# A change to a kernel

A Trainium2 kernel in Tile for eight cores. Each change is traced through the code before it is run; then its result is given, and at the end why.

## The inputs

From the reference program:

~~~python
kernel_name = 'mk_seq_preln_d1_jaxref_r8_8ba3ef'
~~~

The reference program's inputs, by name, type and shape, before any split over the cores:

~~~text
L0_attn_x: bfloat16 [4, 1024, 128]
L0_attn_Wq: bfloat16 [128, 128]
L0_attn_bq: bfloat16 [128]
L0_attn_Wk: bfloat16 [128, 128]
L0_attn_bk: bfloat16 [128]
L0_attn_Wv: bfloat16 [128, 128]
L0_attn_bv: bfloat16 [128]
L0_attn_Wo: bfloat16 [128, 128]
L0_attn_bo: bfloat16 [128]
L0_ffn_Wg: bfloat16 [128, 8]
L0_ffn_Ws1: bfloat16 [128, 256]
L0_ffn_Ws3: bfloat16 [128, 256]
L0_ffn_Ws2: bfloat16 [256, 128]
L0_ffn_We1: bfloat16 [8, 128, 256]
L0_ffn_We3: bfloat16 [8, 128, 256]
L0_ffn_We2: bfloat16 [8, 256, 128]
~~~

## The kernel

This version passes the check below.

~~~python
from contextlib import ExitStack
import ml_dtypes
import numpy as np
from concourse import bass, mybir
BF = mybir.dt.bfloat16
FH = mybir.dt.float16
F32 = mybir.dt.float32
ACT = mybir.ActivationFunctionType
ALU = mybir.AluOpType
ENG = mybir.EngineType
EPS = 1e-5
H, NS = 16, 4
MASKED = -60000.0
SCALE = 1.0 / float(np.sqrt(8.0))
def input_shard_spec():
    return {"L0_attn_x": (("core_a", "core_b"), None, None)}
def kernel(tc, ins, outs):
    nc = tc.nc
    out = outs[0]
    x = ins["L0_attn_x"]
    pid = nc.partition_id()
    par = nc.snap(pid & 1)
    k = np.arange(128)[:, None]
    i = np.arange(64)[None, :]
    masks = np.stack([np.where(k <= 2 * i + p, 0.0, MASKED) for p in range(2)], 0).astype(np.float16)
    mask_d = nc.inline_tensor(masks, name="causal_masks")
    hm = np.zeros((128, H, 128), np.float16)
    for h in range(H):
        hm[8 * h : 8 * h + 8, h, :] = 1.0
    hm_d = nc.inline_tensor(hm, name="head_masks")
    eyes = np.stack([np.eye(128, dtype=ml_dtypes.bfloat16).view(np.float16), np.eye(128, dtype=np.float16)], 1)
    id_d = nc.inline_tensor(eyes, name="idents_bf_fh")
    sel = np.zeros((8, 8, 128), np.float16)
    for e in range(8):
        sel[e, e, :] = 1.0
    sel_d = nc.inline_tensor(sel, name="expert_sel")
    with ExitStack() as st:
        cp = st.enter_context(tc.sbuf_pool(name="const", bufs=1))
        wk = st.enter_context(tc.sbuf_pool(name="work", bufs=2))
        pp = st.enter_context(tc.sbuf_pool(name="probs", bufs=8))
        sm = st.enter_context(tc.sbuf_pool(name="small", bufs=4))
        ff = st.enter_context(tc.sbuf_pool(name="ffn", bufs=4))
        psS = st.enter_context(tc.psum_pool(name="psS", bufs=2))
        psA = st.enter_context(tc.psum_pool(name="psA", bufs=1))
        psH = st.enter_context(tc.psum_pool(name="psH", bufs=2))
        x_sb = cp.tile([128, 8, 128], BF, name="x_sb")
        xv = x[0].rearrange("(s p) d -> p s d", p=128)
        idents = cp.tile([128, 2, 128], FH, name="idents")
        ident, idh = idents[:, 0, :].bitcast(BF), idents[:, 1, :]
        wraw = cp.tile([128, 4, 128], BF, name="wraw")
        bqk = cp.tile([128, 2], BF, name="bqk")
        hmask = cp.tile([128, H, 128], FH, name="hmask")
        bvo = cp.tile([128, 2, 128], BF, name="bvo")
        cmask = cp.tile([128, 64], FH, name="cmask")
        xq = cp.tile([128, NS, 128], BF, name="xq")
        wg = cp.tile([128, 8], BF, name="wg")
        esel = cp.tile([8, 8, 128], FH, name="esel")
        w1 = cp.tile([128, 9, 256], BF, name="w1")
        w3 = cp.tile([128, 9, 256], BF, name="w3")
        w2 = cp.tile([128, 9, 2, 128], BF, name="w2")
        def attn_in(nm):
            return ins["L0_attn_" + nm]
        def ffn_in(nm):
            return ins["L0_ffn_" + nm]
        nc.sync.dma_start(out=x_sb[:, 0:2, :], in_=xv[:, 0:2, :])
        nc.scalar.dma_start(out=idents[:], in_=id_d[:, :, :])
        nc.sync.dma_start(out=wraw[:, 0, :], in_=attn_in("Wq")[:, :])
        nc.scalar.dma_start(out=wraw[:, 1, :], in_=attn_in("Wk")[:, :])
        nc.sync.dma_start(out=hmask[:, 0:8, :], in_=hm_d[:, 0:8, :])
        nc.gpsimd.dma_start(out=bqk[:, 0:1], in_=attn_in("bq")[:, None])
        nc.gpsimd.dma_start(out=bqk[:, 1:2], in_=attn_in("bk")[:, None])
        nc.gpsimd.dma_start(out=cmask[:], in_=mask_d[bass.ds(par, 1), :, :].rearrange("o k i -> (o k) i"))
        nc.sync.dma_start(out=x_sb[:, 2:4, :], in_=xv[:, 2:4, :])
        nc.sync.dma_start(out=wraw[:, 2, :], in_=attn_in("Wv")[:, :])
        nc.sync.dma_start(out=bvo[:, 0, :], in_=attn_in("bv")[None, :].to_broadcast([128, 128]))
        nc.sync.dma_start(out=hmask[:, 8:16, :], in_=hm_d[:, 8:16, :])
        nc.sync.dma_start(out=x_sb[:, 4:8, :], in_=xv[:, 4:8, :])
        nc.sync.dma_start(out=wraw[:, 3, :], in_=attn_in("Wo")[:, :])
        nc.sync.dma_start(out=bvo[:, 1, :], in_=attn_in("bo")[None, :].to_broadcast([128, 128]))
        nc.gpsimd.dma_start(
            out=xq[:], in_=x[0].rearrange("(j p t) d -> p j t d", p=128, t=2)[:, :, bass.ds(par, 1), :].rearrange("p j t d -> p j (t d)")
        )
        nc.sync.dma_start(out=wg[:], in_=ffn_in("Wg")[:, :])
        nc.sync.dma_start(out=esel[:], in_=sel_d[:, :, :])
        nc.sync.dma_start(out=w1[:, 8, :], in_=ffn_in("Ws1")[:, :])
        nc.sync.dma_start(out=w3[:, 8, :], in_=ffn_in("Ws3")[:, :])
        nc.sync.dma_start(out=w2[:, 8], in_=ffn_in("Ws2").rearrange("(c f) d -> f c d", f=128))
        nc.sync.dma_start(out=w1[:, 0:8, :], in_=ffn_in("We1").rearrange("e d f -> d e f"))
        nc.sync.dma_start(out=w3[:, 0:8, :], in_=ffn_in("We3").rearrange("e d f -> d e f"))
        for c in range(2):
            nc.sync.dma_start(out=w2[:, 0:8, c, :], in_=ffn_in("We2").rearrange("e (c f) d -> c f e d", f=128)[c])
        nhalf = cp.tile([128, 8], F32, name="nhalf")
        vaug = cp.tile([128, 8, H, 9], BF, name="vaug")
        bqkf = cp.tile([128, 2], F32, name="bqkf")
        idf = cp.tile([128, 128], F32, name="idf")
        wT = cp.tile([128, 3, 128], BF, name="wT")
        woT = cp.tile([128, 128], F32, name="woT")
        epst = cp.tile([128, 1], F32, name="epst")
        xn = cp.tile([128, 8, 128], FH, name="xn")
        xT = cp.tile([128, 8, 128], FH, name="xT")
        kT = cp.tile([128, 8, 128], FH, name="kT")
        qm = [cp.tile([128, H, 128], FH, name=f"qm{j}") for j in range(NS)]
        mv = cp.tile([128, 8, 2], F32, name="mv")
        rstd = cp.tile([128, 8], F32, name="rstd")
        xb = cp.tile([128, NS, 128], F32, name="xb")
        osb = [cp.tile([128, 128], BF, name=f"osb{j}") for j in range(NS)]
        every = [cp.tile([128, 8, 128], BF, name=f"every{j}") for j in range(NS)]
        xTq = xT[:].rearrange("p s t -> p (s t)").rearrange("p (j i t) -> p j i t", j=NS, t=2)
        sched = tc.manual_schedule(engines={ENG.PE, ENG.Activation, ENG.DVE, ENG.Pool})
        st.enter_context(sched)
        qs = {}
        def bn(src, mvt):
            stt = sm.tile([128, 6], F32, name="bnst")
            nc.vector.bn_stats(stt[:], src)
            nc.vector.bn_aggr(mvt, stt[:])
        def p_stats(j):
            stt = sm.tile([128, 2, 6], F32, name="bnst2")
            for n in range(2):
                nc.vector.bn_stats(stt[:, n, :], x_sb[:, 2 * j + n, :])
            for n in range(2):
                nc.vector.bn_aggr(mv[:, 2 * j + n, :], stt[:, n, :])
        def p_rstd_pool(j):
            sl = slice(2 * j, 2 * j + 2)
            ve = sm.tile([128, 2], F32, name="ve")
            nc.vector.tensor_scalar_add(ve[:], mv[:, sl, 1], EPS)
            nc.gpsimd.tensor_tensor(rstd[:, sl], ve[:], nhalf[:, 0:2], ALU.pow)
        def p_xn(j, eng):
            for s in (2 * j, 2 * j + 1):
                eng.tensor_scalar(xn[:, s, :], x_sb[:, s, :], mv[:, s, 0:1], rstd[:, s : s + 1], ALU.subtract, ALU.mult)
        def p_xT(j):
            sl = slice(2 * j, 2 * j + 2)
            pt = psH.tile([128, 2, 128], FH, tag="hg", name="pt")
            for s in (2 * j, 2 * j + 1):
                nc.tensor.transpose(pt[:, s - 2 * j, :], xn[:, s, :], idh)
            nc.vector.tensor_copy(xT[:, sl, :], pt[:])
        def p_qk(j):
            sl = slice(2 * j, 2 * j + 2)
            pk = psH.tile([128, 512], F32, tag="hg", name="pk")
            nc.tensor.matmul(pk[:, 0:128], wT[:, 0, :], xTq[:, j, :, bass.ds(par, 1)], start=True, stop=True)
            nc.tensor.matmul(pk[:, 256:512], wT[:, 1, :], xT[:, sl, :], start=True, stop=True)
            q = wk.tile([128, 128], FH, name="q")
            qs[j] = q
            nc.vector.tensor_scalar_add(q[:], pk[:, 0:128], bqkf[:, 0:1])
            kp = pk[:, 256:512].rearrange("p (s t) -> p s t", s=2)
            if j == 0:
                nc.scalar.activation(kT[:, sl, :], kp, ACT.Identity, bias=bqkf[:, 1:2])
            else:
                nc.vector.tensor_scalar_add(kT[:, sl, :], kp, bqkf[:, 1:2])
        def p_qm(j, eng, h0, n):
            eng.tensor_tensor(qm[j][:, h0 : h0 + n, :], qs[j][:].unsqueeze(1).to_broadcast([128, n, 128]), hmask[:, h0 : h0 + n, :], ALU.mult)
        def p_v(j):
            pv_ = psH.tile([128, 2, 128], F32, tag="hg", name="pvp")
            for s in (2 * j, 2 * j + 1):
                nc.tensor.matmul(pv_[:, s - 2 * j, :], xT[:, s, :], wT[:, 2, :], start=True, stop=True)
            for s in (2 * j, 2 * j + 1):
                nc.vector.tensor_tensor(
                    vaug[:, s, :, 0:8],
                    pv_[:, s - 2 * j, :].rearrange("p (h d) -> p h d", h=H),
                    bvo[:, 0, :].rearrange("p (h d) -> p h d", h=H),
                    ALU.add,
                )
        units = []
        for j in range(NS):
            order = [2 * j, 2 * j + 1] + list(range(2 * j))
            for kb in order:
                if kb == 2 * j + 1:
                    units.append((j, kb, list(range(16)), 64))
                else:
                    units.append((j, kb, list(range(8)), 0))
                    units.append((j, kb, list(range(8, 16)), 0))
        n_u = len(units)
        s_tiles, p_tiles, pv_t = {}, {}, {}
        last_of = {j: max(u for u in range(n_u) if units[u][0] == j) for j in range(NS)}
        pv_left = {j: sum(len(un[2]) for un in units if un[0] == j) for j in range(NS)}
        pv_first = {j: True for j in range(NS)}
        def e_qk(u):
            j, kb, heads, c0 = units[u]
            n = len(heads)
            s = psS.tile([128, 1024], F32, tag="S", name="S")
            s_tiles[u] = s
            for g in range(2):
                hs = heads[g * n // 2 : (g + 1) * n // 2]
                m = kb >= 2 * j
                nc.tensor.matmul(
                    s[:, 512 * g : 512 * (g + 1)], kT[:, kb, :], qm[j][:, hs[0] : hs[-1] + 1, c0:128], start=True, stop=not m
                )
                if m:
                    sv = s[:, 512 * g : 512 * (g + 1)].rearrange("p (h q) -> p h q", h=n // 2)[:, :, 0:64]
                    nc.tensor.matmul(sv, idh, cmask[:].unsqueeze(1).to_broadcast([128, n // 2, 64]), start=False, stop=True)
        def e_exp(u):
            j, kb, heads, c0 = units[u]
            n, w = len(heads), 128 - c0
            p = pp.tile([128, n, w], BF, tag="P", name="P")
            p_tiles[u] = p
            nc.scalar.activation(p[:], s_tiles.pop(u)[:].rearrange("p (h q) -> p h q", h=n), ACT.Exp, scale=SCALE)
        def e_pv(u):
            j, kb, heads, c0 = units[u]
            if j not in pv_t:
                pv_t[j] = psA.tile([128, H, 9], F32, tag="pv", name="pv")
            p = p_tiles.pop(u)
            for a, h in enumerate(heads):
                pv_left[j] -= 1
                nc.tensor.matmul(
                    pv_t[j][c0:128, h, :], p[:, a, :], vaug[:, kb, h, :], start=pv_first[j], stop=pv_left[j] == 0, skip_group_check=True
                )
                pv_first[j] = False
        x1s, x2Ts, ys = {}, {}, {}
        def g_post(j):
            pv = pv_t[j]
            rl = sm.tile([128, H], F32, name="rl")
            nc.vector.reciprocal(rl[:], pv[:, :, 8])
            a = wk.tile([128, H, 8], F32, name="a")
            nc.vector.tensor_tensor(a[:], pv[:, :, 0:8], rl[:].unsqueeze(2).to_broadcast([128, H, 8]), ALU.mult)
            yield
            pt = psH.tile([128, 128], F32, tag="hg", name="pat")
            nc.tensor.transpose(pt[:], a[:].rearrange("p h d -> p (h d)"), idf[:])
            aT = wk.tile([128, 128], F32, name="aT")
            nc.vector.tensor_copy(aT[:], pt[:])
            yield
            po = psH.tile([128, 128], F32, tag="hg", name="po")
            nc.tensor.matmul(po[:], aT[:], woT[:], start=True, stop=True)
            x1 = wk.tile([128, 128], F32, name="x1")
            x1s[j] = x1
            nc.vector.tensor_tensor(x1[:], po[:], xb[:, j, :], ALU.add)
            mv2 = sm.tile([128, 2], F32, name="mv2")
            bn(x1[:], mv2[:])
            ve = sm.tile([128, 1], F32, name="ve2")
            nc.vector.tensor_scalar_add(ve[:], mv2[:, 1:2], EPS)
            r2 = sm.tile([128, 1], F32, name="r2")
            nc.gpsimd.tensor_tensor(r2[:], ve[:], nhalf[:, 0:1], ALU.pow)
            yield
            xn2 = wk.tile([128, 128], FH, name="xn2")
            nc.vector.tensor_scalar(xn2[:], x1[:], mv2[:, 0:1], r2[:], ALU.subtract, ALU.mult)
            pt2 = psH.tile([128, 128], FH, tag="hg", name="pt2")
            nc.tensor.transpose(pt2[:], xn2[:], idh)
            x2T = wk.tile([128, 9, 128], FH, name="x2T")
            x2Ts[j] = x2T
            nc.vector.tensor_copy(x2T[:, 8, :], pt2[:])
            yield
        def e_gate(j):
            x2T = x2Ts[j]
            pg = psH.tile([128, 8], F32, tag="hg", name="pg")
            nc.tensor.matmul(pg[:], x2T[:, 8, :], wg[:], start=True, stop=True)
            th = sm.tile([128, 8], F32, name="th")
            nc.scalar.activation(th[:], pg[:], ACT.Tanh, scale=0.5)
            return th
        def e_topk(th):
            g = sm.tile([128, 8], F32, name="g")
            nc.vector.tensor_scalar(g[:], th[:], 0.5, 0.5, ALU.mult, ALU.add)
            m8 = sm.tile([128, 8], F32, name="m8")
            nc.vector.max(m8[:], g[:])
            den = sm.tile([128, 1], F32, name="den")
            nc.vector.memset(m8[:, 2:8], -1.0)
            nc.vector.tensor_tensor(den[:], m8[:, 0:1], m8[:, 1:2], ALU.add)
            rest = sm.tile([128, 8], F32, name="rest")
            nc.vector.match_replace(rest[:], m8[:], g[:], 0.0)
            rden = sm.tile([128, 1], F32, name="rden")
            nc.vector.reciprocal(rden[:], den[:])
            seln = sm.tile([128, 8], F32, name="seln")
            nc.vector.tensor_tensor(seln[:], g[:], rest[:], ALU.subtract)
            wgt = sm.tile([128, 8], FH, name="wgt")
            nc.vector.tensor_scalar(wgt[:], seln[:], rden[:], None, ALU.mult)
            return wgt
        def e_wgt(wgt):
            pwt = psH.tile([8, 128], FH, tag="hg", name="pwt")
            nc.tensor.transpose(pwt[:], wgt[:], idh)
            wgT = sm.tile([8, 128], FH, name="wgT")
            nc.vector.tensor_copy(wgT[:], pwt[:])
            return wgT
        def e_wx(j, wgT, c):
            x2T = x2Ts[j]
            pb = psH.tile([128, 4, 128], F32, tag="hg", name="pb")
            for e in range(4):
                nc.tensor.matmul(pb[:, e, :], esel[:, 4 * c + e, :], wgT[:], start=True, stop=True)
            nc.vector.tensor_tensor(x2T[:, 4 * c : 4 * c + 4, :], pb[:], x2T[:, 8, :].unsqueeze(1).to_broadcast([128, 4, 128]), ALU.mult)
        def g_route(j):
            wgt = e_topk(e_gate(j))
            yield
            wgT = e_wgt(wgt)
            yield
            for c in range(2):
                e_wx(j, wgT, c)
                yield
        pend_w2 = []
        def flush_w2(keep=0):
            while len(pend_w2) > keep:
                pend_w2.pop(0)()
        def mm_h(o, j, e):
            for f in range(2):
                nc.tensor.matmul(o[:, f, :], w1[:, e, 128 * f : 128 * f + 128], x2Ts[j][:, 8, :], start=True, stop=True)
        def mm_g(o, j, e):
            for f in range(2):
                nc.tensor.matmul(o[:, f, :], w3[:, e, 128 * f : 128 * f + 128], x2Ts[j][:, e, :], start=True, stop=True)
        def mm_y(j, b, e):
            for f in range(2):
                nc.tensor.matmul(ys[j][:], b[:, f, :], w2[:, e, f, :], start=(e == 8 and f == 0), stop=(e == 7 and f == 1))
        def g_ffn_unit(j, e):
            if e == 8:
                ys[j] = psA.tile([128, 128], F32, tag="y", name="y")
            hg = psH.tile([128, 2, 2, 128], F32, tag="hg", name="hg")
            mm_h(hg[:, 0], j, e)
            mm_g(hg[:, 1], j, e)
            t = ff.tile([128, 2, 128], BF, name="t")
            nc.scalar.activation(t[:], hg[:, 0], ACT.Tanh, scale=0.5)
            a = ff.tile([128, 2, 128], BF, name="fa")
            nc.vector.scalar_tensor_tensor(a[:], t[:], 1.0, hg[:, 0], ALU.add, ALU.mult)
            b = ff.tile([128, 2, 128], BF, name="fb")
            nc.vector.tensor_tensor(b[:], a[:], hg[:, 1], ALU.mult)
            flush_w2(1)
            pend_w2.append(lambda: mm_y(j, b, e))
            yield
        def e_out(j, k):
            nc.vector.scalar_tensor_tensor(osb[j][:], ys[j][:], k, x1s[j][:], ALU.mult, ALU.add)
        def g_ffn(j):
            for e in (8, 0, 1, 2, 3, 4, 5, 6, 7):
                yield from g_ffn_unit(j, e)
            flush_w2()
            e_out(j, 1.0 / 6.0)
        def last_slot(j):
            for _ in g_post(j):
                pass
            th = e_gate(j)
            ys[j] = psA.tile([128, 128], F32, tag="y", name="y")
            silu, prod = {}, {}
            def e_silu(es, h):
                silu[es] = ff.tile([128, len(es), 2, 128], BF, name="tsilu")
                nc.scalar.activation(silu[es][:], h, ACT.Silu)
            def e_prod(es, g):
                prod[es] = ff.tile([128, len(es), 2, 128], BF, name="tprod")
                nc.vector.tensor_tensor(prod[es][:], silu[es][:], g, ALU.mult)
            def e_y(es):
                for n, e in enumerate(es):
                    mm_y(j, prod[es][:, n], e)
            hg = psH.tile([128, 2, 1, 2, 128], F32, tag="hg", name="hg8")
            mm_h(hg[:, 0, 0], j, 8)
            mm_g(hg[:, 1, 0], j, 8)
            pairs = ((0, 1), (2, 3), (4, 5), (6, 7))
            h_t, g_t = {}, {}
            def e_h(es):
                if es[0] < 4:
                    s = psS.tile([128, 2, 2, 2, 128], F32, tag="S", name="S")
                    h_t[es], g_t[es] = s[:, 0], s[:, 1]
                else:
                    h_t[es] = psA.tile([128, 2, 2, 128], F32, tag="pv", name="h45")[:] if es[0] == 4 else psS.tile([128, 2, 2, 2, 128], F32, tag="S", name="S")[:, 0]
                for n, e in enumerate(es):
                    mm_h(h_t[es][:, n], j, e)
                e_silu(es, h_t[es])
            def e_g(es):
                if es not in g_t:
                    g_t[es] = psH.tile([128, 2, 2, 128], F32, tag="hg", name="g2")[:]
                for n, e in enumerate(es):
                    mm_g(g_t[es][:, n], j, e)
                e_prod(es, g_t[es])
            e_silu((8,), hg[:, 0])
            for es in pairs[:3]:
                e_h(es)
            wgt = e_topk(th)
            e_prod((8,), hg[:, 1])
            wgT = e_wgt(wgt)
            e_wx(j, wgT, 0)
            e_wx(j, wgT, 1)
            e_y((8,))
            for n, es in enumerate(pairs):
                e_g(es)
                if n == 0:
                    e_h(pairs[3])
                if n > 0:
                    e_y(pairs[n - 1])
            e_y(pairs[3])
            e_out(j, 1.0 / 3.0)
        ov = out.rearrange("b (j p t) d -> j p b t d", j=NS, t=2)
        def send(j):
            inc = cc.remote_dma_broadcast_einops(every[j][:], osb[j][:], remote_sem=cc.sems[j], repeat="R p f -> S p R f")
            cc.wait_inc(cc.sems[j], inc, acquire=[every[j][:]])
            nc.sync.dma_start(out=ov[j], in_=every[j][:].rearrange("p (b t) d -> p b t d", t=2))
        cc = st.enter_context(tc.collective(replica_groups=[list(range(8))], shared_outs=[e[:] for e in every], sems=NS))
        warm = cp.tile([128, 512], FH, name="warm")
        nc.vector.memset(warm[:], 0.0)
        nc.vector.memset(epst[:], EPS)
        nc.gpsimd.memset(nhalf[:], -0.5)
        nc.gpsimd.memset(vaug[:, :, :, 8:9], 1.0)
        nc.gpsimd.tensor_copy(idf[:], ident)
        wps = psA.tile([128, 512], F32, tag="y", name="wps")
        def warm_up(n):
            for _ in range(n):
                nc.tensor.matmul(wps[:], warm[:, 0:128], warm[:], start=True, stop=True)
        def p_wT(n):
            pw = psH.tile([128, 128], BF, tag="hg", name="pw")
            nc.tensor.transpose(pw[:], wraw[:, n, :], ident)
            nc.vector.tensor_copy(woT[:] if n == 3 else wT[:, n, :], pw[:])
        warm_up(3)
        p_stats(0)
        sd = sm.tile([128, 2], F32, name="sd")
        nc.scalar.activation(sd[:], mv[:, 0:2, 1], ACT.Sqrt, bias=epst[:])
        nc.vector.reciprocal(rstd[:, 0:2], sd[:])
        pw = psH.tile([128, 2, 128], BF, tag="hg", name="pwqk")
        for n in range(2):
            nc.tensor.transpose(pw[:, n, :], wraw[:, n, :], ident)
        warm_up(1)
        nc.scalar.copy(wT[:, 0:2, :], pw[:])
        nc.scalar.preload_act_table(ACT.Exp)
        p_xn(0, nc.vector)
        nc.vector.tensor_copy(bqkf[:], bqk[:])
        p_xT(0)
        p_stats(1)
        p_rstd_pool(1)
        p_qk(0)
        p_qm(0, nc.vector, 0, 4)
        p_qm(0, nc.vector, 4, 4)
        e_qk(0)
        p_qm(0, nc.vector, 8, 8)
        e_qk(1)
        p_xn(1, nc.vector)
        p_wT(2)
        p_xT(1)
        p_v(0)
        p_qk(1)
        p_qm(1, nc.vector, 0, 4)
        p_qm(1, nc.vector, 4, 4)
        def g_prologue():
            p_stats(2)
            p_rstd_pool(2)
            yield
            p_qm(1, nc.vector, 8, 8)
            p_wT(3)
            yield
            p_v(1)
            p_xn(2, nc.vector)
            nc.gpsimd.tensor_tensor(xb[:], xq[:], bvo[:, 1, :].unsqueeze(1).to_broadcast([128, NS, 128]), ALU.add)
            yield
            p_xT(2)
            p_stats(3)
            p_rstd_pool(3)
            yield
            p_qk(2)
            p_qm(2, nc.gpsimd, 0, 4)
            yield
            p_qm(2, nc.gpsimd, 4, 4)
            p_xn(3, nc.vector)
            p_v(2)
            yield
            p_qm(2, nc.gpsimd, 8, 4)
            p_xT(3)
            yield
            p_qm(2, nc.gpsimd, 12, 4)
            p_qk(3)
            yield
            p_v(3)
            yield
            for g in range(0, H, 4):
                p_qm(3, nc.gpsimd, g, 4)
                yield
        pros, posts, ffns = [g_prologue()], [], []
        def step(queue):
            while queue:
                if next(queue[0], "end") != "end":
                    return True
                queue.pop(0)
            return False
        def g_slot_post(j):
            yield from g_post(j)
            yield from g_route(j)
            ffns.append(g_slot_ffn(j))
        def g_slot_ffn(j):
            yield from g_ffn(j)
            send(j)
        pend_pv = []
        for u in range(n_u):
            e_exp(u)
            if 2 <= u + 1 < n_u:
                e_qk(u + 1)
            pend_pv.append((u + (2 if u < 8 else 1), u))
            step(ffns)
            for dl, v in sorted(pend_pv):
                if dl <= u:
                    e_pv(v)
                    pend_pv.remove((dl, v))
                    if pv_left[units[v][0]] == 0 and units[v][0] < NS - 1:
                        posts.append(g_slot_post(units[v][0]))
                        step(posts)
            step(pros)
            step(posts)
        for dl, v in sorted(pend_pv):
            e_pv(v)
        while step(posts) or step(ffns):
            pass
        nc.scalar.preload_act_table_set("silu_and_others")
        last_slot(NS - 1)
        send(NS - 1)
~~~

## The check

Each version is built for the chip and then run in the instruction-level simulator with its race detector on. The run must end, and the outputs must be finite and agree with the reference within bounds. A version can fail by a data race, a semaphore race, a deadlock, NaN or inf, wrong values, a read of memory that it has not written, or a refusal by the build. The simulator fills memory that was never written with NaN and refuses most reads of bytes that still belong to an earlier tile. Tile gives a tile its slot at its first write; tiles of one tag take their slots in the order in which the code first writes them, while other ready work may be reordered; a deadlock over slots is found when the kernel is built.

## Change 1, to the kernel above

~~~diff
--- before.py
+++ after.py
@@ -42,6 +42,8 @@
         ff = st.enter_context(tc.sbuf_pool(name="ffn", bufs=4))
         psS = st.enter_context(tc.psum_pool(name="psS", bufs=2))
         psA = st.enter_context(tc.psum_pool(name="psA", bufs=1))
+        fb = st.enter_context(tc.sbuf_pool(name="ffnb", bufs=18))
+        tl = st.enter_context(tc.sbuf_pool(name="tail", bufs=10))
         psH = st.enter_context(tc.psum_pool(name="psH", bufs=2))
         x_sb = cp.tile([128, 8, 128], BF, name="x_sb")
         xv = x[0].rearrange("(s p) d -> p s d", p=128)
@@ -67,8 +69,8 @@
         nc.sync.dma_start(out=wraw[:, 0, :], in_=attn_in("Wq")[:, :])
         nc.scalar.dma_start(out=wraw[:, 1, :], in_=attn_in("Wk")[:, :])
         nc.sync.dma_start(out=hmask[:, 0:8, :], in_=hm_d[:, 0:8, :])
-        nc.gpsimd.dma_start(out=bqk[:, 0:1], in_=attn_in("bq")[:, None])
-        nc.gpsimd.dma_start(out=bqk[:, 1:2], in_=attn_in("bk")[:, None])
+        nc.sync.dma_start(out=bqk[:, 0:1], in_=attn_in("bq")[:, None])
+        nc.sync.dma_start(out=bqk[:, 1:2], in_=attn_in("bk")[:, None])
         nc.gpsimd.dma_start(out=cmask[:], in_=mask_d[bass.ds(par, 1), :, :].rearrange("o k i -> (o k) i"))
         nc.sync.dma_start(out=x_sb[:, 2:4, :], in_=xv[:, 2:4, :])
         nc.sync.dma_start(out=wraw[:, 2, :], in_=attn_in("Wv")[:, :])
@@ -127,31 +129,36 @@
         def p_xn(j, eng):
             for s in (2 * j, 2 * j + 1):
                 eng.tensor_scalar(xn[:, s, :], x_sb[:, s, :], mv[:, s, 0:1], rstd[:, s : s + 1], ALU.subtract, ALU.mult)
-        def p_xT(j):
-            sl = slice(2 * j, 2 * j + 2)
+        def p_xT_mm(j):
             pt = psH.tile([128, 2, 128], FH, tag="hg", name="pt")
             for s in (2 * j, 2 * j + 1):
                 nc.tensor.transpose(pt[:, s - 2 * j, :], xn[:, s, :], idh)
-            nc.vector.tensor_copy(xT[:, sl, :], pt[:])
-        def p_qk(j):
-            sl = slice(2 * j, 2 * j + 2)
+            return pt
+        def p_xT_cp(j, pt):
+            nc.vector.tensor_copy(xT[:, 2 * j : 2 * j + 2, :], pt[:])
+        def p_qk_mm(j):
             pk = psH.tile([128, 512], F32, tag="hg", name="pk")
             nc.tensor.matmul(pk[:, 0:128], wT[:, 0, :], xTq[:, j, :, bass.ds(par, 1)], start=True, stop=True)
-            nc.tensor.matmul(pk[:, 256:512], wT[:, 1, :], xT[:, sl, :], start=True, stop=True)
+            nc.tensor.matmul(pk[:, 256:512], wT[:, 1, :], xT[:, 2 * j : 2 * j + 2, :], start=True, stop=True)
+            return pk
+        def p_qk_cp(j, pk):
             q = wk.tile([128, 128], FH, name="q")
             qs[j] = q
             nc.vector.tensor_scalar_add(q[:], pk[:, 0:128], bqkf[:, 0:1])
             kp = pk[:, 256:512].rearrange("p (s t) -> p s t", s=2)
+            kt = kT[:, 2 * j : 2 * j + 2, :]
             if j == 0:
-                nc.scalar.activation(kT[:, sl, :], kp, ACT.Identity, bias=bqkf[:, 1:2])
+                nc.scalar.activation(kt, kp, ACT.Identity, bias=bqkf[:, 1:2])
             else:
-                nc.vector.tensor_scalar_add(kT[:, sl, :], kp, bqkf[:, 1:2])
+                nc.vector.tensor_scalar_add(kt, kp, bqkf[:, 1:2])
         def p_qm(j, eng, h0, n):
             eng.tensor_tensor(qm[j][:, h0 : h0 + n, :], qs[j][:].unsqueeze(1).to_broadcast([128, n, 128]), hmask[:, h0 : h0 + n, :], ALU.mult)
-        def p_v(j):
+        def p_v_mm(j):
             pv_ = psH.tile([128, 2, 128], F32, tag="hg", name="pvp")
             for s in (2 * j, 2 * j + 1):
                 nc.tensor.matmul(pv_[:, s - 2 * j, :], xT[:, s, :], wT[:, 2, :], start=True, stop=True)
+            return pv_
+        def p_v_cp(j, pv_):
             for s in (2 * j, 2 * j + 1):
                 nc.vector.tensor_tensor(
                     vaug[:, s, :, 0:8],
@@ -159,6 +166,12 @@
                     bvo[:, 0, :].rearrange("p (h d) -> p h d", h=H),
                     ALU.add,
                 )
+        def p_wT_mm(n):
+            pw = psH.tile([128, 128], BF, tag="hg", name="pw")
+            nc.tensor.transpose(pw[:], wraw[:, n, :], ident)
+            return pw
+        def p_wT_cp(n, pw):
+            nc.vector.tensor_copy(woT[:] if n == 3 else wT[:, n, :], pw[:])
         units = []
         for j in range(NS):
             order = [2 * j, 2 * j + 1] + list(range(2 * j))
@@ -205,6 +218,8 @@
                 )
                 pv_first[j] = False
         x1s, x2Ts, ys = {}, {}, {}
+        def misc(shape, dt, name):
+            return psA.tile(shape, dt, tag="misc", name=name)
         def g_post(j):
             pv = pv_t[j]
             rl = sm.tile([128, H], F32, name="rl")
@@ -212,13 +227,14 @@
             a = wk.tile([128, H, 8], F32, name="a")
             nc.vector.tensor_tensor(a[:], pv[:, :, 0:8], rl[:].unsqueeze(2).to_broadcast([128, H, 8]), ALU.mult)
             yield
-            pt = psH.tile([128, 128], F32, tag="hg", name="pat")
+            pt = misc([128, 128], F32, "pat")
             nc.tensor.transpose(pt[:], a[:].rearrange("p h d -> p (h d)"), idf[:])
+            yield
             aT = wk.tile([128, 128], F32, name="aT")
             nc.vector.tensor_copy(aT[:], pt[:])
-            yield
-            po = psH.tile([128, 128], F32, tag="hg", name="po")
+            po = misc([128, 128], F32, "po")
             nc.tensor.matmul(po[:], aT[:], woT[:], start=True, stop=True)
+            yield
             x1 = wk.tile([128, 128], F32, name="x1")
             x1s[j] = x1
             nc.vector.tensor_tensor(x1[:], po[:], xb[:, j, :], ALU.add)
@@ -231,18 +247,20 @@
             yield
             xn2 = wk.tile([128, 128], FH, name="xn2")
             nc.vector.tensor_scalar(xn2[:], x1[:], mv2[:, 0:1], r2[:], ALU.subtract, ALU.mult)
-            pt2 = psH.tile([128, 128], FH, tag="hg", name="pt2")
+            pt2 = misc([128, 128], FH, "pt2")
             nc.tensor.transpose(pt2[:], xn2[:], idh)
+            yield
             x2T = wk.tile([128, 9, 128], FH, name="x2T")
             x2Ts[j] = x2T
             nc.vector.tensor_copy(x2T[:, 8, :], pt2[:])
-            yield
+            pg = misc([128, 8], F32, "pg")
+            pgs[j] = pg
+            nc.tensor.matmul(pg[:], x2T[:, 8, :], wg[:], start=True, stop=True)
+            yield
+        pgs = {}
         def e_gate(j):
-            x2T = x2Ts[j]
-            pg = psH.tile([128, 8], F32, tag="hg", name="pg")
-            nc.tensor.matmul(pg[:], x2T[:, 8, :], wg[:], start=True, stop=True)
             th = sm.tile([128, 8], F32, name="th")
-            nc.scalar.activation(th[:], pg[:], ACT.Tanh, scale=0.5)
+            nc.scalar.activation(th[:], pgs[j][:], ACT.Tanh, scale=0.5)
             return th
         def e_topk(th):
             g = sm.tile([128, 8], F32, name="g")
@@ -261,112 +279,145 @@
             wgt = sm.tile([128, 8], FH, name="wgt")
             nc.vector.tensor_scalar(wgt[:], seln[:], rden[:], None, ALU.mult)
             return wgt
-        def e_wgt(wgt):
-            pwt = psH.tile([8, 128], FH, tag="hg", name="pwt")
+        def e_wgt_mm(wgt):
+            pwt = misc([8, 128], FH, "pwt")
             nc.tensor.transpose(pwt[:], wgt[:], idh)
+            return pwt
+        def e_wgt_cp(pwt):
             wgT = sm.tile([8, 128], FH, name="wgT")
             nc.vector.tensor_copy(wgT[:], pwt[:])
             return wgT
-        def e_wx(j, wgT, c):
-            x2T = x2Ts[j]
+        def e_wx_mm(wgT, c):
             pb = psH.tile([128, 4, 128], F32, tag="hg", name="pb")
             for e in range(4):
                 nc.tensor.matmul(pb[:, e, :], esel[:, 4 * c + e, :], wgT[:], start=True, stop=True)
+            return pb
+        def e_wx(j, pb, c):
+            x2T = x2Ts[j]
             nc.vector.tensor_tensor(x2T[:, 4 * c : 4 * c + 4, :], pb[:], x2T[:, 8, :].unsqueeze(1).to_broadcast([128, 4, 128]), ALU.mult)
         def g_route(j):
-            wgt = e_topk(e_gate(j))
-            yield
-            wgT = e_wgt(wgt)
-            yield
-            for c in range(2):
-                e_wx(j, wgT, c)
-                yield
-        pend_w2 = []
-        def flush_w2(keep=0):
-            while len(pend_w2) > keep:
-                pend_w2.pop(0)()
+            th = e_gate(j)
+            yield
+            pwt = e_wgt_mm(e_topk(th))
+            yield
+            wgT = e_wgt_cp(pwt)
+            pb = e_wx_mm(wgT, 0)
+            yield
+            e_wx(j, pb, 0)
+            pb = e_wx_mm(wgT, 1)
+            yield
+            e_wx(j, pb, 1)
         def mm_h(o, j, e):
             for f in range(2):
                 nc.tensor.matmul(o[:, f, :], w1[:, e, 128 * f : 128 * f + 128], x2Ts[j][:, 8, :], start=True, stop=True)
         def mm_g(o, j, e):
             for f in range(2):
                 nc.tensor.matmul(o[:, f, :], w3[:, e, 128 * f : 128 * f + 128], x2Ts[j][:, e, :], start=True, stop=True)
-        def mm_y(j, b, e):
+        def mm_y(j, b, e, first, last):
             for f in range(2):
-                nc.tensor.matmul(ys[j][:], b[:, f, :], w2[:, e, f, :], start=(e == 8 and f == 0), stop=(e == 7 and f == 1))
-        def g_ffn_unit(j, e):
-            if e == 8:
-                ys[j] = psA.tile([128, 128], F32, tag="y", name="y")
+                nc.tensor.matmul(ys[j][:], b[:, f, :], w2[:, e, f, :], start=first and f == 0, stop=last and f == 1)
+        ORDER = (8, 0, 1, 2, 3, 4, 5, 6, 7)
+        prods = {}
+        def f_mm(j, e):
             hg = psH.tile([128, 2, 2, 128], F32, tag="hg", name="hg")
             mm_h(hg[:, 0], j, e)
             mm_g(hg[:, 1], j, e)
+            return hg
+        def f_tanh(hg):
             t = ff.tile([128, 2, 128], BF, name="t")
             nc.scalar.activation(t[:], hg[:, 0], ACT.Tanh, scale=0.5)
+            return t
+        def f_prod(j, e, hg, t):
             a = ff.tile([128, 2, 128], BF, name="fa")
             nc.vector.scalar_tensor_tensor(a[:], t[:], 1.0, hg[:, 0], ALU.add, ALU.mult)
-            b = ff.tile([128, 2, 128], BF, name="fb")
+            b = fb.tile([128, 2, 128], BF, name="fb")
             nc.vector.tensor_tensor(b[:], a[:], hg[:, 1], ALU.mult)
-            flush_w2(1)
-            pend_w2.append(lambda: mm_y(j, b, e))
-            yield
+            prods[j, e] = b[:]
         def e_out(j, k):
             nc.vector.scalar_tensor_tensor(osb[j][:], ys[j][:], k, x1s[j][:], ALU.mult, ALU.add)
-        def g_ffn(j):
-            for e in (8, 0, 1, 2, 3, 4, 5, 6, 7):
-                yield from g_ffn_unit(j, e)
-            flush_w2()
-            e_out(j, 1.0 / 6.0)
-        def last_slot(j):
-            for _ in g_post(j):
-                pass
+        def wide_h(s, j, es):
+            for n, e in enumerate(es):
+                mm_h(s[:, n], j, e)
+        def wide_g(s, j, es):
+            for n, e in enumerate(es):
+                mm_g(s[:, n], j, e)
+        def wide_silu(h, es):
+            a = tl.tile([128, len(es), 2, 128], BF, tag="tsilu", name="tsilu")
+            nc.scalar.activation(a[:], h[:, 0 : len(es)], ACT.Silu)
+            return a
+        def wide_prod(a, g, j, es, k):
+            b = tl.tile([128, len(es), 2, 128], BF, tag="tprod", name="tprod")
+            nc.vector.scalar_tensor_tensor(b[:], a[:], k, g[:, 0 : len(es)], ALU.mult, ALU.mult)
+            for n, e in enumerate(es):
+                prods[j, e] = b[:, n]
+        def wide_tile():
+            s = psS.tile([128, 2, 2, 2, 128], F32, tag="S", name="S")
+            return s[:, 0], s[:, 1]
+        def tail(j, jp, left):
+            jobs = [left[n : n + 2] for n in range(0, len(left), 2)]
+            post = g_post(j)
+            def job(es):
+                h, g = wide_tile()
+                wide_h(h, jp, es)
+                wide_g(g, jp, es)
+                return es, g, wide_silu(h, es)
+            def job_end(es, g, a):
+                wide_prod(a, g, jp, es, 2.0)
+            next(post)
+            live = [job(es) for es in jobs[:2]]
+            next(post)
+            next(post)
+            next(post)
+            for jb in live:
+                job_end(*jb)
+            live = [job(es) for es in jobs[2:]]
+            next(post)
+            for jb in live:
+                job_end(*jb)
+            next(post)
             th = e_gate(j)
-            ys[j] = psA.tile([128, 128], F32, tag="y", name="y")
-            silu, prod = {}, {}
-            def e_silu(es, h):
-                silu[es] = ff.tile([128, len(es), 2, 128], BF, name="tsilu")
-                nc.scalar.activation(silu[es][:], h, ACT.Silu)
-            def e_prod(es, g):
-                prod[es] = ff.tile([128, len(es), 2, 128], BF, name="tprod")
-                nc.vector.tensor_tensor(prod[es][:], silu[es][:], g, ALU.mult)
-            def e_y(es):
-                for n, e in enumerate(es):
-                    mm_y(j, prod[es][:, n], e)
             hg = psH.tile([128, 2, 1, 2, 128], F32, tag="hg", name="hg8")
             mm_h(hg[:, 0, 0], j, 8)
             mm_g(hg[:, 1, 0], j, 8)
-            pairs = ((0, 1), (2, 3), (4, 5), (6, 7))
-            h_t, g_t = {}, {}
-            def e_h(es):
-                if es[0] < 4:
-                    s = psS.tile([128, 2, 2, 2, 128], F32, tag="S", name="S")
-                    h_t[es], g_t[es] = s[:, 0], s[:, 1]
-                else:
-                    h_t[es] = psA.tile([128, 2, 2, 128], F32, tag="pv", name="h45")[:] if es[0] == 4 else psS.tile([128, 2, 2, 2, 128], F32, tag="S", name="S")[:, 0]
-                for n, e in enumerate(es):
-                    mm_h(h_t[es][:, n], j, e)
-                e_silu(es, h_t[es])
-            def e_g(es):
-                if es not in g_t:
-                    g_t[es] = psH.tile([128, 2, 2, 128], F32, tag="hg", name="g2")[:]
-                for n, e in enumerate(es):
-                    mm_g(g_t[es][:, n], j, e)
-                e_prod(es, g_t[es])
-            e_silu((8,), hg[:, 0])
-            for es in pairs[:3]:
-                e_h(es)
+            pairs = [[0, 1], [2, 3], [4, 5], [6, 7]]
+            silu = [None] * 4
+            h_t, g_t = [None] * 4, [None] * 4
+            a8 = wide_silu(hg[:, 0], [8])
+            for n in range(2):
+                h_t[n], g_t[n] = wide_tile()
+                wide_h(h_t[n], j, pairs[n])
+                silu[n] = wide_silu(h_t[n], pairs[n])
+            if jp is not None:
+                ys[jp] = psA.tile([128, 128], F32, tag="pv", name="y_prev")
+                for e in ORDER:
+                    mm_y(jp, prods[jp, e], e, e == 8, e == 7)
             wgt = e_topk(th)
-            e_prod((8,), hg[:, 1])
-            wgT = e_wgt(wgt)
-            e_wx(j, wgT, 0)
-            e_wx(j, wgT, 1)
-            e_y((8,))
-            for n, es in enumerate(pairs):
-                e_g(es)
+            pwt = e_wgt_mm(wgt)
+            e_out(jp, 1.0 / 6.0)
+            send(jp)
+            wide_prod(a8, hg[:, 1], j, [8], 1.0)
+            wgT = e_wgt_cp(pwt)
+            for c in range(2):
+                e_wx(j, e_wx_mm(wgT, c), c)
+            h_t[2] = psA.tile([128, 2, 2, 128], F32, tag="pv", name="h45")[:]
+            wide_h(h_t[2], j, pairs[2])
+            silu[2] = wide_silu(h_t[2], pairs[2])
+            ys[j] = misc([128, 128], F32, "y")
+            mm_y(j, prods[j, 8], 8, True, False)
+            for n in range(4):
+                if n == 2:
+                    g_t[2] = psH.tile([128, 2, 2, 128], F32, tag="hg", name="g45")[:]
+                wide_g(g_t[n], j, pairs[n])
+                wide_prod(silu[n], g_t[n], j, pairs[n], 1.0)
                 if n == 0:
-                    e_h(pairs[3])
+                    h_t[3], g_t[3] = wide_tile()
+                    wide_h(h_t[3], j, pairs[3])
+                    silu[3] = wide_silu(h_t[3], pairs[3])
                 if n > 0:
-                    e_y(pairs[n - 1])
-            e_y(pairs[3])
+                    for e in pairs[n - 1]:
+                        mm_y(j, prods[j, e], e, False, False)
+            for e in pairs[3]:
+                mm_y(j, prods[j, e], e, False, e == 7)
             e_out(j, 1.0 / 3.0)
         ov = out.rearrange("b (j p t) d -> j p b t d", j=NS, t=2)
         def send(j):
@@ -380,14 +431,10 @@
         nc.gpsimd.memset(nhalf[:], -0.5)
         nc.gpsimd.memset(vaug[:, :, :, 8:9], 1.0)
         nc.gpsimd.tensor_copy(idf[:], ident)
-        wps = psA.tile([128, 512], F32, tag="y", name="wps")
+        wps = psA.tile([128, 512], F32, tag="misc", name="wps")
         def warm_up(n):
             for _ in range(n):
                 nc.tensor.matmul(wps[:], warm[:, 0:128], warm[:], start=True, stop=True)
-        def p_wT(n):
-            pw = psH.tile([128, 128], BF, tag="hg", name="pw")
-            nc.tensor.transpose(pw[:], wraw[:, n, :], ident)
-            nc.vector.tensor_copy(woT[:] if n == 3 else wT[:, n, :], pw[:])
         warm_up(3)
         p_stats(0)
         sd = sm.tile([128, 2], F32, name="sd")
@@ -400,90 +447,126 @@
         nc.scalar.copy(wT[:, 0:2, :], pw[:])
         nc.scalar.preload_act_table(ACT.Exp)
         p_xn(0, nc.vector)
-        nc.vector.tensor_copy(bqkf[:], bqk[:])
-        p_xT(0)
+        pt = p_xT_mm(0)
+        warm_up(1)
+        p_xT_cp(0, pt)
         p_stats(1)
         p_rstd_pool(1)
-        p_qk(0)
+        nc.vector.tensor_copy(bqkf[:], bqk[:])
+        pk = p_qk_mm(0)
+        warm_up(2)
+        p_qk_cp(0, pk)
         p_qm(0, nc.vector, 0, 4)
         p_qm(0, nc.vector, 4, 4)
         e_qk(0)
         p_qm(0, nc.vector, 8, 8)
+        p_xn(1, nc.vector)
         e_qk(1)
-        p_xn(1, nc.vector)
-        p_wT(2)
-        p_xT(1)
-        p_v(0)
-        p_qk(1)
+        pw = p_wT_mm(2)
+        pt = p_xT_mm(1)
+        p_wT_cp(2, pw)
+        p_xT_cp(1, pt)
+        pk = p_qk_mm(1)
+        pvp = p_v_mm(0)
+        p_qk_cp(1, pk)
         p_qm(1, nc.vector, 0, 4)
         p_qm(1, nc.vector, 4, 4)
+        p_v_cp(0, pvp)
         def g_prologue():
             p_stats(2)
             p_rstd_pool(2)
-            yield
             p_qm(1, nc.vector, 8, 8)
-            p_wT(3)
-            yield
-            p_v(1)
+            pw = p_wT_mm(3)
+            yield
+            p_wT_cp(3, pw)
             p_xn(2, nc.vector)
+            pvp = p_v_mm(1)
             nc.gpsimd.tensor_tensor(xb[:], xq[:], bvo[:, 1, :].unsqueeze(1).to_broadcast([128, NS, 128]), ALU.add)
             yield
-            p_xT(2)
+            p_v_cp(1, pvp)
+            pt = p_xT_mm(2)
+            yield
+            p_xT_cp(2, pt)
+            pk = p_qk_mm(2)
             p_stats(3)
             p_rstd_pool(3)
             yield
-            p_qk(2)
+            p_qk_cp(2, pk)
+            pvp = p_v_mm(2)
             p_qm(2, nc.gpsimd, 0, 4)
             yield
             p_qm(2, nc.gpsimd, 4, 4)
+            p_v_cp(2, pvp)
             p_xn(3, nc.vector)
-            p_v(2)
+            pt = p_xT_mm(3)
             yield
             p_qm(2, nc.gpsimd, 8, 4)
-            p_xT(3)
+            p_xT_cp(3, pt)
+            pk = p_qk_mm(3)
             yield
             p_qm(2, nc.gpsimd, 12, 4)
-            p_qk(3)
-            yield
-            p_v(3)
-            yield
+            p_qk_cp(3, pk)
+            pvp = p_v_mm(3)
+            yield
+            p_v_cp(3, pvp)
             for g in range(0, H, 4):
                 p_qm(3, nc.gpsimd, g, 4)
                 yield
-        pros, posts, ffns = [g_prologue()], [], []
+        pros, posts = [g_prologue()], []
         def step(queue):
             while queue:
                 if next(queue[0], "end") != "end":
                     return True
                 queue.pop(0)
             return False
+        todo = []
         def g_slot_post(j):
             yield from g_post(j)
             yield from g_route(j)
-            ffns.append(g_slot_ffn(j))
-        def g_slot_ffn(j):
-            yield from g_ffn(j)
-            send(j)
-        pend_pv = []
+            todo.extend((j, e) for e in ORDER)
+        RATE = [1 + (u % 3 == 0) for u in range(n_u)]
+        pend_pv, flight, y_jobs = [], [], []
         for u in range(n_u):
             e_exp(u)
+            ts = [(j, e, hg, f_tanh(hg)) for j, e, hg in flight]
             if 2 <= u + 1 < n_u:
                 e_qk(u + 1)
-            pend_pv.append((u + (2 if u < 8 else 1), u))
-            step(ffns)
+            fresh = any(w >= 0 and units[w][0] != units[u][0] for w in (u - 1, u - 2))
+            pend_pv.append((u + (2 if fresh or u < 8 else 1), u))
             for dl, v in sorted(pend_pv):
                 if dl <= u:
                     e_pv(v)
                     pend_pv.remove((dl, v))
                     if pv_left[units[v][0]] == 0 and units[v][0] < NS - 1:
                         posts.append(g_slot_post(units[v][0]))
-                        step(posts)
+                        next(posts[-1])
+            if y_jobs:
+                j = y_jobs[0]
+                if j not in ys:
+                    ys[j] = misc([128, 128], F32, "y")
+                    for e in ORDER[:5]:
+                        mm_y(j, prods[j, e], e, e == 8, False)
+                else:
+                    for e in ORDER[5:]:
+                        mm_y(j, prods[j, e], e, False, e == 7)
+                    e_out(j, 1.0 / 6.0)
+                    send(j)
+                    y_jobs.pop(0)
+            else:
+                step(posts)
+            for j, e, hg, t in ts:
+                f_prod(j, e, hg, t)
+                if e == 7:
+                    y_jobs.append(j)
             step(pros)
-            step(posts)
+            flight = []
+            for _ in range(RATE[u] if u < n_u - 1 else 0):
+                if todo:
+                    j, e = todo.pop(0)
+                    flight.append((j, e, f_mm(j, e)))
+        nc.scalar.preload_act_table_set("silu_and_others")
         for dl, v in sorted(pend_pv):
             e_pv(v)
-        while step(posts) or step(ffns):
-            pass
-        nc.scalar.preload_act_table_set("silu_and_others")
-        last_slot(NS - 1)
+        assert not posts and not y_jobs and all(j == NS - 2 for j, e in todo), (len(posts), y_jobs, todo)
+        tail(NS - 1, NS - 2, [e for j, e in todo])
         send(NS - 1)
~~~

### Trace

**Step 1, the diff in order.**
- New SBUF pools `fb` (18 buffers) and `tl` (10 buffers).
- The `bqk` loads move from gpsimd to sync.
- `p_xT`, `p_qk`, `p_v` and `p_wT` split into matmul and copy halves (tag `hg`).
- `misc`, a one-bank tag in `psA`, takes `pat`, `po`, `pt2`, `pg`, `pwt`, `y` and `wps`.
- `g_post` gains yields and ends with `pg`; `g_route` is re-cut into steps.
- FFN units become `f_mm`, `f_tanh` and `f_prod`, with products kept in `prods`.
- `tail` replaces `last_slot`: slot 2's FFN runs in wide tiles of tag `S`, and `y_prev` and `h45` use tag `pv`.
- The main loop gets `RATE`, `flight`, `todo`, `y_jobs`, the `fresh` deadline and an assert. The silu preload moves before the last `e_pv`.

**Step 2, space.** `psS` is 2 x 4 KiB = 4 banks, `psA` holds `pv` and `misc` = 2 banks, and `psH` has 2. The sum is 8, exactly PSUM. In SBUF, `fb` adds 18 x 512 B = 9 KiB, and `tl` adds 2 tags x 10 x 1 KiB = 20 KiB. Constants are near 60 KiB and `probs` 16 KiB, so the total is far below 208 KiB.

**Step 3, unit and PV table.** Units per slot are 3, 7, 11 and 15, so u = 0-2, 3-9, 10-20, 21-35, and `n_u` = 36. Deadlines: unit 2 at u=4, 9 at u=10, 10 at u=12, 20 at u=21, 21 at u=23. Slot 0's PV ends at u=4 and its `rl` and `a` reads are issued there; slot 1's first PV is at u=5. The pairs (10, 12) and (21, 23) behave the same. The single `pv` buffer is always read before its next writer in code order.

**Step 4, does the single `misc` bank deadlock between a half-finished post and `y`?** If `pat` were written but unread when `y` started, `e_out` would sit before the `aT` copy on VectorE and close a cycle. Counting steps: slot 0 runs #1 and #2 at u=4, #3-#7 at u=5-9, #8 at u=10, #9 at 11, #10 at 12. At u=13 #11 ends, fills `todo`, and slot 1's #2 follows. Flights at the ends of u=13..19 are e8; e0; e1,e2; e3; e4; e5,e6; e7. `f_prod` of e7 at u=20 appends the y job, which runs at u=21 and 22. Slot 1 reached #9 at u=20, and #9 begins with `wgT = e_wgt_cp(pwt)`, so `misc` is free.

**Step 5, the second y job.** Slot 1 runs #10 at u=23 and #11 at u=24, where slot 2's #2 also runs. Flights from u=24: e8,e0; e1; e2; e3,e4; e5; e6; e7 at u=30. The y job is appended at u=31 and runs at u=32 and 33. Slot 2 is at #9 in u=31, again past the `pwt` read. #10 comes at u=34 and #11 at u=35, with no flight. `posts` and `y_jobs` are empty and `todo` holds nine entries, all j=2, so the assert holds.

**Step 6, the two `hg` buffers.** The prologue keeps one tile between yields: `pw`, `pvp`, `pt`, `pk`, and so on, up to `p_v_cp(3)` at u=8. Slot 0's `pb` starts at u=11. At u=20 and u=31 `pb` coexists with one flight (e7): two tiles, which fits. Two flights are issued only after that trip's `f_prod` calls. Before the loop, `pw`/`pt` and then `pk`/`pvp` are pairs, each copied in order.

**Step 7, who writes before the first read.** `woT` and `xb` are written at u=1, while `po` and `x1` need them at u=5 and 6. `qm[2]` is complete at u=7, and `e_qk(10)` and `e_qk(11)` are issued at u=9 and 10. `qm[3]` is complete at u=11 for `e_qk(21)` at u=20. `vaug` for blocks 2-3 is copied at u=2 and read at u=5; blocks 4-5 at u=5, and blocks 6-7 at u=8. `wT[:, 2]` is copied before `p_v_mm(0)`. `pgs` is bound before any generator runs.

**Step 8, two-buffer work tiles.** `x1(2)` at u=26 needs `x1(0)`, last read at u=22; `x1(3)` in the tail needs `x1(1)`, read at u=33. `x2T(2)` at u=28 needs `x2T(0)`, last read by e7 at u=19; `x2T(3)` needs `x2T(1)`, done at u=30. All are free.

**Step 9, five jobs on two `S` buffers.** The nine leftovers give [8,0], [1,2], [3,4], [5,6], [7]. The second list issues three jobs before any `job_end`, so job 4's first matmul waits for job 2's tile, whose last reader is a later `wide_prod`. Is that a cycle? TensorE holds at job 4, and `pt2`'s transpose lies behind it. VectorE next has `xn2`, which needs only `x1`, `mv2` and `r2`, then `wide_prod` for job 2, which needs job 2's matmuls and Silu, all ahead of the hold. It does not need `pt2`; the `x2T` copy comes one `next(post)` later, after all the `job_end` calls. ScalarE's Silu for job 2 precedes the Silu for job 4. The wait resolves.

**Step 10, remaining tail buffers.** `tsilu` has 5 + 1 + 4 = 10 tiles and `tprod` the same, matching ten buffers. The six `next(post)` calls reach `pg`. Tag `pv` goes slot 3's PV, `y_prev` (read by `e_out(jp, ...)`), then `h45`, all in code order. `misc` goes `pg`, `pwt`, `y`, with `wgT` copied before `y`. The `S` tile for pair 3 follows pair 0's `wide_prod`. `g45` follows the `hg8` and `pb` reads.

**Step 11, arithmetic and PSUM bits.** `(tanh+1)*h*g` is 2 silu(h) g; slot 2 uses Silu with k=2.0, and both take 1/6. Slot 3 uses 1.0 and 1/3. Each `y` has one `start` at e=8, f=0 and owns its bank until `e_out`, so no other `start` clears its has_written bits, which the Trainium skill (PSUM) says would cover the whole bank. `wide_prod` and `f_prod` each read one PSUM tensor per instruction, and matmul outputs are 128 columns inside one bank.

**Step 12, engines and sends.** Every slot keeps its own semaphore and its own `osb` and `every`. `send(jp)` follows `e_out(jp)`, and no later Pool arithmetic in the tail feeds slot 3. The `bqk` loads are plain copies without cast, legal on sync. Tanh after the silu table load also occurred in the old tail, and the skill's table routine loads a missing set before each activation. How `wait_inc` is placed is not printed.

**Step 13, weighing.** No fault was found. The riskiest access is job 4's write into a reused `S` tile before its release is coded. It is closed by `next(post)` there holding only `xn2` on VectorE, so `wide_prod` of job 2 can run. The version is expected to pass, with a slot deadlock as the remaining risk.

Verdict before the run: it passes the check (chance of passing: 83 in 100).

### Result

The version passed the check.

## Why change 1 passed

A near version deadlocked:

~~~text
concourse.bass_interp.DeadlockException: Deadlock detected!
Tile tprod_1392 (needed by I-1393, InstTensorScalarPtr from kernel.py::349) is waiting for a slot of tag 'tprod' (without tag= or offset=, a tile's tag is its name) of pool 'ffn' (bufs=4); all of that tag's slots are held by tprod_1351, tprod_1353, tprod_1388, tprod_1390.
If the tiles on a line above must be live at the same time, raise bufs= for their tag or give some of them another tag.
Core 0, ins I-1395, InstTensorCopy from kernel.py::254 deadlocked waiting for instruction I-1393, InstTensorScalarPtr from kernel.py::349 to start in instruction I-1395
[cut]
~~~

From that version to this one:

~~~diff
--- before.py
+++ after.py
@@ -44,4 +44,5 @@
         psA = st.enter_context(tc.psum_pool(name="psA", bufs=1))
         fb = st.enter_context(tc.sbuf_pool(name="ffnb", bufs=18))
+        tl = st.enter_context(tc.sbuf_pool(name="tail", bufs=10))
         psH = st.enter_context(tc.psum_pool(name="psH", bufs=2))
         x_sb = cp.tile([128, 8, 128], BF, name="x_sb")
@@ -342,9 +343,9 @@
                 mm_g(s[:, n], j, e)
         def wide_silu(h, es):
-            a = ff.tile([128, len(es), 2, 128], BF, name="tsilu")
+            a = tl.tile([128, len(es), 2, 128], BF, tag="tsilu", name="tsilu")
             nc.scalar.activation(a[:], h[:, 0 : len(es)], ACT.Silu)
             return a
         def wide_prod(a, g, j, es, k):
-            b = ff.tile([128, len(es), 2, 128], BF, name="tprod")
+            b = tl.tile([128, len(es), 2, 128], BF, tag="tprod", name="tprod")
             nc.vector.scalar_tensor_tensor(b[:], a[:], k, g[:, 0 : len(es)], ALU.mult, ALU.mult)
             for n, e in enumerate(es):
~~~

The easiest place to break is the tail's product tiles. Slot 2 leaves nine experts, so `jobs` has five groups, and every `tprod` stays live until `mm_y(jp, prods[jp, e], ...)`. That loop comes after `pg`, the `hg8` matmuls and the `wide_h` matmuls of `pairs[0]` and `pairs[1]`.

In the near version `tprod` came from `ff` with 4 buffers. The message shows `tprod_1392`, needed by I-1393, waiting while four tiles hold the slots. They match the first four groups. The first slot holds the products of experts 8 and 0, so the fifth `wide_prod` needs `mm_y` for both to release it. On TensorE those `mm_y` matmuls stand behind `pg`, which reads `x2T[:, 8, :]`. The copy that writes it is coded after the fifth `wide_prod` on VectorE; it is likely the blocked InstTensorCopy I-1395. That closes the cycle.

The passing version takes the tiles from `tl`, `bufs=10`. The tail writes 5 + 1 + 4 = 10 `tprod` tiles, so none waits for a slot. `tsilu` also has ten, though each of the first five is released by its own `job_end`. The deciding rule, that a slot is released only after its tile's last reader, is inferred from the message, which shows all four slots still held. The near version's cycle is a build-time finding and reaches no chip; behaviour on a chip is not run.

The trace in hindsight. The forecast was right. Step 10 decided it: "5 + 1 + 4 = 10 tiles" against ten buffers closes the near version's fault, though it does not trace the cycle that fewer buffers would make. Step 9 checks the neighbouring `S` wait, and its order recounts correctly.

Step 11 is false in "matmul outputs are 128 columns": `pk[:, 256:512]` is 256 columns, `wps` is 512 and `pg` is 8. All still fit one bank.

The unit deadlines, post steps and flights of steps 3 to 5 recount correctly. Step 12 left the placement of `wait_inc` open: by default it executes nothing, and later accesses to the `acquire=` buffers wait. The pass settles that doubt for the checker only; step 13's slot deadlock, found when the kernel is built, it settles outright.

To carry over. When a tail keeps products from several groups until one late accumulation loop, count all tiles of that tag live before the loop, and check whether the loop's TensorE position depends on a VectorE copy coded after the last product.
